# Attention phase: finer-grained waits and reordered issue across the Vector and Tensor engines (conditioning weights, latent projection, scores, output projection)

A Trainium2 kernel in raw Bass, reviewed for correctness before it was run.

## The reference

~~~python
import numpy as np
import jax
import jax.numpy as jnp
def _softmax(x, axis=-1):
    return jax.nn.softmax(x, axis=axis)
def _gelu(x):
    return jax.nn.gelu(x, approximate=True)
def _silu(x):
    return jax.nn.silu(x)
def _sigmoid(x):
    return jax.nn.sigmoid(x)
def _layernorm(x, axis=-1, eps=1e-05):
    m = jnp.mean(x, axis=axis, keepdims=True)
    v = jnp.var(x, axis=axis, keepdims=True)
    return (x - m) / jnp.sqrt(v + eps)
def _scatter_add(tgt, idx, src, axis=0):
    return tgt.at[idx].add(src)
def _segment_sum(src, seg, n):
    return jax.ops.segment_sum(src, seg, n)
kernel_name = 'mk_adaln_attn_ffn_d1_seqx_r4_6fad38'
def setup_inputs(seed: int=0):
    np.random.seed(seed)
    _w = jnp.asarray
    def _rec_inputs():
        import jax
        import jax.numpy as jnp
        _rk = jax.random.key(seed)
        x = -0.000125 + 0.9999 * jax.random.normal(jax.random.fold_in(_rk, 1), (64, 64, 512), jnp.float32)
        _lenS = 64 - jax.random.randint(jax.random.fold_in(_rk, 7), (64,), 0, max(1, 64 // 4) + 1, jnp.int32)
        _lenS2 = 64 - jax.random.randint(jax.random.fold_in(_rk, 8), (64,), 0, max(1, 64 // 4) + 1, jnp.int32)
        itok_B_0_7 = jax.random.randint(jax.random.fold_in(_rk, 11), (64,), 0, 8, jnp.int32)
        fside_8xS_0 = -0.00162727 + 0.0609077 * jax.random.normal(jax.random.fold_in(_rk, 12), (8, 64), jnp.float32)
        itok_B_0_6 = jax.random.randint(jax.random.fold_in(_rk, 13), (64,), 0, 7, jnp.int32)
        return (x, itok_B_0_7, fside_8xS_0, itok_B_0_6)
    x, itok_B_0_7, fside_8xS_0, itok_B_0_6 = _rec_inputs()
    def _L0_cond_setup():
        import jax, jax.numpy as jnp
        import numpy as np
        B, C, T = (64, 64, 512)
        D, N = (64, 8)
        key = jax.random.key(seed)
        k_x, k_s, k_w, k_b = jax.random.split(key, 4)
        scale = 1.0 / np.sqrt(C)
        x = jax.random.normal(k_x, (B, C, T), dtype=jnp.float32)
        subjects = jax.random.randint(k_s, (B,), 0, N, dtype=jnp.int64)
        weights = jax.random.normal(k_w, (N, C, D), dtype=jnp.float32) * scale
        bias = jax.random.normal(k_b, (N, D), dtype=jnp.float32) * scale
        return {'x': x, 'subjects': subjects, 'weights': weights, 'bias': bias}
    _L0_cond_all = _L0_cond_setup()
    _L0_cond_in = {k: v for k, v in _L0_cond_all.items() if k in ('weights',)}
    del _L0_cond_all
    def _L0_attn_setup():
        import jax, jax.numpy as jnp
        import numpy as np
        B, T, C = (2, 512, 512)
        NH, DH, DHR, L = (16, 128, 64, 128)
        BASE = 10000.0
        def _rope_tables(t, d):
            freq = jnp.arange(1, t + 1, dtype=jnp.float32)[:, None]
            pos = jnp.repeat(jnp.arange(d // 2, dtype=jnp.float32), 2)[None]
            theta = jnp.exp(-pos / d * jnp.log(BASE))
            return (jnp.cos(freq * theta), jnp.sin(freq * theta))
        def _rope(x, t_start=0):
            b, t, d = x.shape
            cos, sin = _rope_tables(t_start + t, d)
            cos, sin = (cos[t_start:t_start + t], sin[t_start:t_start + t])
            xf = x.astype(jnp.float32)
            xr = xf.reshape(b, t, d // 2, 2)
            rot = jnp.stack([-xr[..., 1], xr[..., 0]], axis=-1).reshape(b, t, d)
            return (xf * cos + rot * sin).astype(x.dtype)
        key = jax.random.key(seed)
        ks = jax.random.split(key, 13)
        s = 0.02
        return {'x': jax.random.normal(ks[0], (B, T, C), jnp.float32), 'WA': jax.random.normal(ks[1], (C, 2 * L), jnp.float32) * s, 'bA': jnp.zeros((2 * L,), jnp.float32), 'WB': jax.random.normal(ks[2], (2 * L, DHR), jnp.float32) * s, 'bB': jnp.zeros((DHR,), jnp.float32), 'WC': jax.random.normal(ks[3], (2 * L, DHR * NH), jnp.float32) * s, 'bC': jnp.zeros((DHR * NH,), jnp.float32), 'WUQ': jax.random.normal(ks[4], (L, NH * DH), jnp.float32) * s, 'WUK': jax.random.normal(ks[5], (L, NH * DH), jnp.float32) * s, 'WUV': jax.random.normal(ks[6], (L, NH * DH), jnp.float32) * s, 'WZ': jax.random.normal(ks[7], (NH * DH, C), jnp.float32) * s, 'bZ': jnp.zeros((C,), jnp.float32)}
    _L0_attn_all = _L0_attn_setup()
    _L0_attn_in = {k: v for k, v in _L0_attn_all.items() if k in ('WA', 'bA', 'WB', 'bB', 'WC', 'bC', 'WUQ', 'WUK', 'WUV', 'WZ', 'bZ')}
    del _L0_attn_all
    def _L0_cond2_setup():
        import jax, jax.numpy as jnp
        import numpy as np
        B, T, D_IN, D_OUT = (16, 512, 512, 512)
        N_ADAPTERS, RANK = (8, 16)
        key = jax.random.key(seed)
        k_x, k_w, k_a, k_b, k_s, k_idx = jax.random.split(key, 6)
        x = jax.random.normal(k_x, (B, T, D_IN), dtype=jnp.float32)
        W = jax.random.normal(k_w, (D_OUT, D_IN), dtype=jnp.float32) * (1.0 / np.sqrt(D_IN))
        A = jax.random.normal(k_a, (N_ADAPTERS, RANK, D_IN), dtype=jnp.float32) * 0.02
        Bm = jax.random.normal(k_b, (N_ADAPTERS, D_OUT, RANK), dtype=jnp.float32) * 0.02
        scalings = jnp.ones((N_ADAPTERS,), dtype=jnp.float32)
        adapter_idx = jax.random.randint(k_idx, (B,), 0, N_ADAPTERS, dtype=jnp.int32)
        return {'x': x, 'W': W, 'A': A, 'Bm': Bm, 'scalings': scalings, 'adapter_idx': adapter_idx}
    _L0_cond2_all = _L0_cond2_setup()
    _L0_cond2_in = {k: v for k, v in _L0_cond2_all.items() if k in ('W', 'A', 'Bm', 'scalings')}
    del _L0_cond2_all
    def _L0_ffn_setup():
        import jax, jax.numpy as jnp
        import numpy as np
        B, T, D, E, H = (4, 512, 512, 4, 2048)
        TOPK = 2
        CAPACITY_FACTOR = 1
        key = jax.random.key(seed)
        k0, k1, k2, k3 = jax.random.split(key, 4)
        x = jax.random.normal(k0, (B, T, D), dtype=jnp.float32)
        Wg = jax.random.normal(k1, (D, E), dtype=jnp.float32) * 0.02
        bg = jnp.zeros((E,), dtype=jnp.float32)
        W1 = jax.random.normal(k2, (E, D, H), dtype=jnp.float32) * (1.0 / np.sqrt(D))
        W2 = jax.random.normal(k3, (E, H, D), dtype=jnp.float32) * (1.0 / np.sqrt(H))
        return {'x': x, 'Wg': Wg, 'bg': bg, 'W1': W1, 'W2': W2}
    _L0_ffn_all = _L0_ffn_setup()
    _L0_ffn_in = {k: v for k, v in _L0_ffn_all.items() if k in ('Wg', 'bg', 'W1', 'W2')}
    del _L0_ffn_all
    return {'x': x, 'itok_B_0_7': itok_B_0_7, 'fside_8xS_0': fside_8xS_0, 'itok_B_0_6': itok_B_0_6, 'L0_cond_weights': _L0_cond_in['weights'], 'L0_attn_WA': _L0_attn_in['WA'], 'L0_attn_bA': _L0_attn_in['bA'], 'L0_attn_WB': _L0_attn_in['WB'], 'L0_attn_bB': _L0_attn_in['bB'], 'L0_attn_WC': _L0_attn_in['WC'], 'L0_attn_bC': _L0_attn_in['bC'], 'L0_attn_WUQ': _L0_attn_in['WUQ'], 'L0_attn_WUK': _L0_attn_in['WUK'], 'L0_attn_WUV': _L0_attn_in['WUV'], 'L0_attn_WZ': _L0_attn_in['WZ'], 'L0_attn_bZ': _L0_attn_in['bZ'], 'L0_cond2_W': _L0_cond2_in['W'], 'L0_cond2_A': _L0_cond2_in['A'], 'L0_cond2_Bm': _L0_cond2_in['Bm'], 'L0_cond2_scalings': _L0_cond2_in['scalings'], 'L0_ffn_Wg': _L0_ffn_in['Wg'], 'L0_ffn_bg': _L0_ffn_in['bg'], 'L0_ffn_W1': _L0_ffn_in['W1'], 'L0_ffn_W2': _L0_ffn_in['W2']}
def reference(x, itok_B_0_7, fside_8xS_0, itok_B_0_6, L0_cond_weights, L0_attn_WA, L0_attn_bA, L0_attn_WB, L0_attn_bB, L0_attn_WC, L0_attn_bC, L0_attn_WUQ, L0_attn_WUK, L0_attn_WUV, L0_attn_WZ, L0_attn_bZ, L0_cond2_W, L0_cond2_A, L0_cond2_Bm, L0_cond2_scalings, L0_ffn_Wg, L0_ffn_bg, L0_ffn_W1, L0_ffn_W2):
    import jax
    import jax.numpy as jnp
    def _L0_cond_ref(x, subjects, weights, bias):
        import jax, jax.numpy as jnp
        import numpy as np
        B, C, T = (64, 64, 512)
        D, N = (64, 8)
        w = weights[subjects]
        b = bias[subjects]
        out = jnp.einsum('bct,bcd->bdt', x, w)
        out = out + b[:, :, None]
        return out
    def _L0_attn_ref(x, WA, bA, WB, bB, WC, bC, WUQ, WUK, WUV, WZ, bZ):
        import jax, jax.numpy as jnp
        import numpy as np
        B, T, C = (2, 512, 512)
        NH, DH, DHR, L = (16, 128, 64, 128)
        BASE = 10000.0
        def _rope_tables(t, d):
            freq = jnp.arange(1, t + 1, dtype=jnp.float32)[:, None]
            pos = jnp.repeat(jnp.arange(d // 2, dtype=jnp.float32), 2)[None]
            theta = jnp.exp(-pos / d * jnp.log(BASE))
            return (jnp.cos(freq * theta), jnp.sin(freq * theta))
        def _rope(x, t_start=0):
            b, t, d = x.shape
            cos, sin = _rope_tables(t_start + t, d)
            cos, sin = (cos[t_start:t_start + t], sin[t_start:t_start + t])
            xf = x.astype(jnp.float32)
            xr = xf.reshape(b, t, d // 2, 2)
            rot = jnp.stack([-xr[..., 1], xr[..., 0]], axis=-1).reshape(b, t, d)
            return (xf * cos + rot * sin).astype(x.dtype)
        b, t, _ = x.shape
        h = x @ WA + bA
        kv_lat, q_lat = jnp.split(h, 2, axis=-1)
        kRt = _rope(h @ WB + bB, 0)
        qRt = _rope(h @ WC + bC, 0)
        qRt = qRt.reshape(b, t, NH, DHR).transpose(0, 2, 1, 3)
        q = (q_lat @ WUQ).reshape(b, t, NH, DH).transpose(0, 2, 1, 3)
        k = (kv_lat @ WUK).reshape(b, t, NH, DH).transpose(0, 2, 1, 3)
        v = (kv_lat @ WUV).reshape(b, t, NH, DH).transpose(0, 2, 1, 3)
        qf = jnp.concatenate([q, qRt], axis=-1)
        kf = jnp.concatenate([k, jnp.broadcast_to(kRt[:, None], (b, NH, t, DHR))], axis=-1)
        dk = DH + DHR
        scores = jnp.einsum('bhqd,bhkd->bhqk', qf.astype(jnp.float32), kf.astype(jnp.float32)) * dk ** (-0.5)
        causal = jnp.tril(jnp.ones((t, t), dtype=bool))
        scores = jnp.where(causal, scores, -jnp.inf)
        attn = jax.nn.softmax(scores, axis=-1)
        out = jnp.einsum('bhqk,bhkd->bhqd', attn, v.astype(jnp.float32)).astype(x.dtype)
        out = out.transpose(0, 2, 1, 3).reshape(b, t, NH * DH)
        return out @ WZ + bZ
    def _L0_cond2_ref(x, W, A, Bm, scalings, adapter_idx):
        import jax, jax.numpy as jnp
        import numpy as np
        B, T, D_IN, D_OUT = (16, 512, 512, 512)
        N_ADAPTERS, RANK = (8, 16)
        H = jnp.einsum('btd,od->bto', x, W)
        A_b = A[adapter_idx]
        B_b = Bm[adapter_idx]
        s_b = scalings[adapter_idx]
        xa = jnp.einsum('btd,brd->btr', x, A_b)
        delta = jnp.einsum('btr,bor->bto', xa, B_b)
        delta = jax.lax.stop_gradient(delta * s_b[:, None, None])
        return H + delta
    def _L0_ffn_ref(x, Wg, bg, W1, W2):
        import jax, jax.numpy as jnp
        import numpy as np
        B, T, D, E, H = (4, 512, 512, 4, 2048)
        TOPK = 2
        CAPACITY_FACTOR = 1
        Bq, Tq, Dq = x.shape
        N = Bq * Tq
        capacity = int(N * CAPACITY_FACTOR / E)
        flat_x = x.reshape(N, Dq)
        logits = flat_x @ Wg + bg
        top_vals, top_idx = jax.lax.top_k(logits, TOPK)
        sparse = jnp.full_like(logits, -jnp.inf)
        sparse = sparse.at[jnp.arange(N)[:, None], top_idx].set(top_vals)
        probs = jax.nn.softmax(sparse, axis=-1)
        out = jnp.zeros_like(flat_x)
        for i in range(E):
            assigned = (top_idx == i).any(axis=-1)
            score = jnp.where(assigned, probs[:, i], -jnp.inf)
            sel_p, sel_idx = jax.lax.top_k(score, capacity)
            p = jnp.where(jnp.isfinite(sel_p), sel_p, 0.0)[:, None]
            tok = flat_x[sel_idx]
            h = jax.nn.gelu(tok @ W1[i], approximate=False)
            y = h @ W2[i] * p
            out = out.at[sel_idx].add(y)
        return out.reshape(Bq, Tq, Dq)
    x = x + _L0_attn_ref(_L0_cond_ref(x, itok_B_0_7, L0_cond_weights, fside_8xS_0), L0_attn_WA, L0_attn_bA, L0_attn_WB, L0_attn_bB, L0_attn_WC, L0_attn_bC, L0_attn_WUQ, L0_attn_WUK, L0_attn_WUV, L0_attn_WZ, L0_attn_bZ)
    x = x + _L0_ffn_ref(_L0_cond2_ref(x, L0_cond2_W, L0_cond2_A, L0_cond2_Bm, L0_cond2_scalings, itok_B_0_6), L0_ffn_Wg, L0_ffn_bg, L0_ffn_W1, L0_ffn_W2)
    return x
_drawn_inputs = setup_inputs
def setup_inputs(seed=0):
    import zlib
    import numpy as np
    out = dict(_drawn_inputs(seed))
    spreads = {'L0_attn_bA': (0.0, 0.1),
     'L0_attn_bB': (0.0, 0.8),
     'L0_attn_bC': (0.0, 0.8),
     'L0_attn_bZ': (0.0, 0.1),
     'L0_cond2_scalings': (1.0, 0.553),
     'L0_ffn_bg': (0.0, 0.1)}
    factors = {'fside_8xS_0': 6.009,
     'L0_attn_WB': 6.441,
     'L0_attn_WC': 8.0,
     'L0_attn_WUQ': 8.0,
     'L0_attn_WUK': 6.575}
    for name, (base, spread) in spreads.items():
        noise = np.random.default_rng([zlib.crc32(name.encode()), seed]).standard_normal(out[name].shape)
        drawn = base * np.exp(spread * noise) if base else spread * noise
        out[name] = jnp.asarray(drawn.astype(out[name].dtype))
    for name, factor in factors.items():
        out[name] = (out[name] * factor).astype(out[name].dtype)
    return out
~~~

## The kernel before

This version passed the check below.

Parts that the change does not touch are left out, as marked.

~~~python
from contextlib import ExitStack
import numpy as np
import concourse.bass as bass
from concourse import mybir
F32 = mybir.dt.float32
F32R = mybir.dt.float32r
BF16 = mybir.dt.bfloat16
I32 = mybir.dt.int32
U32 = mybir.dt.uint32
ALU = mybir.AluOpType
ACT = mybir.ActivationFunctionType
AX = mybir.AxisListType.X
P = 128
B, C, T = 64, 64, 512
NSUB, NADAPT, RANK = 8, 8, 16
NH, DH, DR, L = 16, 128, 64, 128
SCALE = float(np.float32((DH + DR) ** -0.5))
MASKED = -1.0e30
TC = T // P
GB = 8
NG = B // GB
GT = GB * C
NPAIR = GT // P
NU = NH // 2
NTOK = B * C
NT = NTOK // P
NE, HID = 4, 2048
CAP = NTOK // NE
NCH = CAP // P
HC = HID // P
TRIALS = 15
TABLES = {
# ... lines 33 to 57 left out
def const_table(name):
    columns = const_columns()
    return np.concatenate([columns[n] for n in TABLES[name]], 1).astype(np.float32)
def split_product(nc, out, pairs, start=True, stop=True):
    last = None
    for n, ((ah, al), (bh, bl)) in enumerate(pairs):
        nc.tensor.matmul(out, ah, bh, start=start and n == 0, stop=False)
        nc.tensor.matmul(out, ah, bl, start=False, stop=False)
        last = nc.tensor.matmul(out, al, bh, start=False, stop=stop and n == len(pairs) - 1)
    return last
def absorb_weights(nc, K, A, W):
    HG = NH // 4
    with ExitStack() as ctx:
        def sb(name, shape, dt=F32):
            return ctx.enter_context(nc.sbuf_tensor(name, shape, dt))
        def bank(name):
            return ctx.enter_context(nc.psum_tensor(name, [P, 512], F32))
        def sem(name):
            return ctx.enter_context(nc.semaphore(name))
        up = {n: sb(f"up_{n}", [P, NH * DH]) for n in "qkv"}
        wz = sb("wz_raw", [P, NH, T])
        wa = sb("wa_raw", [P, TC, 2 * L])
        wc = sb("wc_raw", [P, 2, DR * NH])
# ... lines 81 to 98 left out
        def _(sp):
# ... lines 100 to 102 left out
            for i in range(HG):
                sp.dma_start(wz[:, 4 * i:4 * i + 4, :], wz_d[:, 4 * i:4 * i + 4, :]).then_inc(wz_in[i], 16)
            with nc.allow_non_contiguous_dma(reason="a few small vectors, once"):
                sp.dma_start(wa[:, :, :], A["WA"].rearrange("(c p) n -> p c n", p=P)).then_inc(small_in, 16)
# ... lines 107 to 119 left out
        SMALL = 16 * 13
        @block.scalar
        def _(act):
# ... lines 123 to 134 left out
            act.wait_ge(small_in, SMALL)
            nc.scalar.copy(W["WAh"][:, :, :], wa[:, :, :]).then_inc(s_hi, 1)
            nc.scalar.copy(W["WCh"][:, :, :], wc[:, :, :]).then_inc(s_hi, 1)
            nc.scalar.copy(W["WBh"][:, :, :, :],
                           wb[:, :, :].unsqueeze(2).to_broadcast([P, 2, 2, DR])).then_inc(s_hi, 1)
        @block.gpsimd
        def _(pool):
            nc.gpsimd.memset(K["wblk"][:, :, :], 0.0).then_inc(zeroed, 1)
            nc.gpsimd.memset(K["qrope"][:, :, :, :], 0.0).then_inc(zeroed, 1)
            pool.wait_ge(s_hi, 1)
            nc.gpsimd.tensor_tensor(W["WAl"][:, :, :], wa[:, :, :], W["WAh"][:, :, :].bitcast(F32),
                                    ALU.subtract).then_inc(s_lo, 1)
            pool.wait_ge(s_hi, 2)
# ... lines 148 to 174 left out
        def _(pe):
# ... lines 176 to 187 left out
            for i in range(HG):
# ... lines 189 to 195 left out
                for j in range(4):
                    cols = slice(j * P, (j + 1) * P)
                    last = nc.tensor.matmul(bank_a[:, cols], upT["q"][:, s, cols], upT["k"][:, s, cols],
                                            start=True, stop=True)
                last.then_inc(a_mm, 1)
                pe.wait_ge(t_ev["v"], i + 1)
                pe.wait_ge(wz_in[i], 16)
                for j in range(4):
                    if i >= 1:
                        pe.wait_ge(m_lo, 4 * (i - 1) + j + 1)
                    nc.tensor.matmul(bank_m[j][:, :], upT["v"][:, s, j * P:(j + 1) * P], wz[:, 4 * i + j, :],
                                     start=True, stop=True).then_inc(m_mm, 1)
def attention(nc, K, A, W, out):
    with ExitStack() as ctx:
        def sb(name, shape, dt=F32):
            return ctx.enter_context(nc.sbuf_tensor(name, shape, dt))
        def bank(name):
            return ctx.enter_context(nc.psum_tensor(name, [P, 512], F32))
        def sem(name):
            return ctx.enter_context(nc.semaphore(name))
        x_cond = sb("x_cond", [P, NPAIR, T])
        x_res = sb("x_res", [P, NPAIR, T])
        cond_h, cond_l = sb("cond_h", [P, TC, GT], F32R), sb("cond_l", [P, TC, GT], F32R)
        lat32 = sb("lat32", [P, 2, GT])
        lat_h, lat_l = sb("lat_h", [P, 2, GT], F32R), sb("lat_l", [P, 2, GT], F32R)
# ... lines 221 to 237 left out
        bank_o = [bank(f"bank_o{t}") for t in range(NPAIR)]
        names = """x_in xres_in xres_biased x2_out wblk_ready bias_sel_ready bias_mm bias_ev cond_mm cond_ev cond_hi
            cond_lo_even cond_lo_odd lat_mm lat_ev lat_hi lat_lo kb_mm kvt_mm kvt_ev raw_ev swap_ev cos_ev sin_ev rope_done
            qc_mm qn0_mm qn1_mm qn0_ev qn1_ev score_mm score_ev max_ev sub_ev exp_ev sum_ev inv_ev prob_ev pt_mm pt_ev
            mixe_mm mixo_mm mixe_hi mixo_hi mixe_lo mixo_lo wz_mm x2_ev""".split()
        S = {n: sem("at_" + n) for n in names}
# ... lines 244 to 246 left out
        NR = NU + 1
# ... lines 248 to 253 left out
        def _(sp):
# ... lines 255 to 257 left out
            def body(g, more):
                if more:
                    sp.wait_ge(S["cond_mm"], g * TC + TC)
                    sp.dma_start(x_cond[:, :, :], x_d[g + 1]).then_inc(S["x_in"], 16)
                for t in range(NPAIR):
# ... lines 263 to 269 left out
        def _(pool):
# ... lines 271 to 275 left out
            def cond_lo(g):
                for c in range(0, TC, 2):
                    pool.wait_ge(S["cond_hi"], g * TC + c + 1)
                    nc.gpsimd.tensor_tensor(cond_l[:, c, :], cond32[0][:, :], cond_h[:, c, :].bitcast(F32),
                                            ALU.subtract).then_inc(S["cond_lo_even"], 1)
            def rope_cos(r, cos, first=False):
                pool.wait_ge(S["raw_ev"], r + 1)
                if not first:
                    pool.wait_ge(S["rope_done"], r)
                v = raw[:, :].rearrange("p (b t) -> p b t", b=GB)
                nc.gpsimd.tensor_tensor(by_cos[:, :].rearrange("p (b t) -> p b t", b=GB), v,
                                        cos.unsqueeze(1).to_broadcast([P, GB, C]), ALU.mult).then_inc(S["cos_ev"], 1)
            def q_rope_cos(g, u):
                rope_cos(g * NR + 1 + u, K.parts["cosq"][:, u * C:(u + 1) * C])
            def first():
                bias_rows(0)
                cond_lo(0)
                rope_cos(0, K.parts["cosk"], first=True)
            def body(g, more):
                q_rope_cos(g, 0)
                for u in range(NU):
                    if u + 1 < NU:
                        q_rope_cos(g, u + 1)
                    elif more:
                        pool.wait_ge(S["rope_done"], g * NR + NR)
                        bias_rows(g + 1)
                    pool.wait_ge(S["inv_ev"], g * NU + u + 1)
# ... lines 303 to 311 left out
                if more:
                    cond_lo(g + 1)
                    rope_cos((g + 1) * NR, K.parts["cosk"])
            over_groups(pool, first, body)
        @block.scalar
        def _(act):
# ... lines 318 to 320 left out
            def cond_hi(g, c):
                act.wait_ge(S["cond_ev"], g * TC + c + 1)
                nc.scalar.copy(cond_h[:, c, :], cond32[c % 2][:, :]).then_inc(S["cond_hi"], 1)
            def latent(g, i):
                act.wait_ge(S["lat_mm"], g * 2 + i + 1)
                nc.scalar.activation(lat32[:, i, :], (bank_a, bank_s)[i][:, :], ACT.Identity,
                                     bias=K["bA"][:, i:i + 1]).then_inc(S["lat_ev"], 1)
# ... lines 328 to 339 left out
            def q_rope_raw(g, u):
                rope_raw(g * NR + 1 + u, S["qc_mm"], g * NU + u + 1, bank_a, K["bC"][:, u:u + 1])
            def q_nope_evac(g, u, h):
                act.wait_ge(S[f"qn{h}_mm"], g * NU + u + 1)
# ... lines 344 to 349 left out
            def mix_hi(g, u):
                for j, (k, bk) in enumerate((("mixe", bank_b), ("mixo", bank_d))):
                    act.wait_ge(S[k + "_mm"], g * NU + u + 1)
                    nc.scalar.copy(mix_h[:, u % 2, :, :, j, :].rearrange("p h n t -> p n h t"),
                                   bk[:, :].rearrange("p (n h t) -> p n h t", n=NPAIR, h=2)
                                   ).then_inc(S[k + "_hi"], 1)
            def first():
# ... lines 357 to 363 left out
            def body(g, more):
# ... lines 365 to 376 left out
                    if u + 1 < NU:
                        q_nope_evac(g, u + 1, 1)
                    if u >= 1:
                        mix_hi(g, u - 1)
                if more:
                    bias_evac(g + 1)
                prob_transposed(g, NU - 1)
                if more:
                    cond_hi(g + 1, 0)
                mix_hi(g, NU - 1)
                if more:
                    for c in range(1, TC):
                        cond_hi(g + 1, c)
                    latent(g + 1, 0)
                    latent(g + 1, 1)
                    kv_tokens(g + 1)
                    rope_raw((g + 1) * NR, S["kb_mm"], g + 2, bank_d, K["bB"][:, 0:1])
            over_groups(act, first, body)
        @block.vector
        def _(dve):
            COND_BANK = (bank_d, bank_s, bank_a, bank_s)
            def group_inputs(g):
                for j in range(GB):
                    h, n = j % 2, j // 2
                    rows = slice(h * C, (h + 1) * C)
                    s = dve.value_load(K["subj"][0:1, bass.ds(g * GB + j, 1)], min_val=0, max_val=NSUB - 1)
                    nc.vector.tensor_copy(K["wblk"][rows, n, rows], K["wsub"][rows, bass.ds(s, 1), :].squeeze(1)
                                          ).then_inc(S["wblk_ready"], 1)
            def cond_evac(g, c, first=False):
                dve.wait_ge(S["bias_ev"], g + 1)
                dve.wait_ge(S["cond_mm"], g * TC + c + 1)
                if not first or c >= 2:
                    dve.wait_ge(S[("cond_lo_even", "cond_lo_odd")[c % 2]], g * (TC // 2) + c // 2)
                nc.vector.tensor_tensor(cond32[c % 2][:, :], COND_BANK[c][:, :], bias_bc[:, :],
                                        ALU.add).then_inc(S["cond_ev"], 1)
            def cond_lo(g, c):
                dve.wait_ge(S["cond_hi"], g * TC + c + 1)
                nc.vector.tensor_tensor(cond_l[:, c, :], cond32[1][:, :], cond_h[:, c, :].bitcast(F32),
                                        ALU.subtract).then_inc(S["cond_lo_odd"], 1)
            def latent_lo(g, i):
                dve.wait_ge(S["lat_hi"], g * 2 + i + 1)
                nc.vector.tensor_tensor(lat_l[:, i, :], lat32[:, i, :], lat_h[:, i, :].bitcast(F32),
                                        ALU.subtract).then_inc(S["lat_lo"], 1)
            def rope_sin(r, sin, first=False):
# ... lines 421 to 427 left out
                if not first:
                    dve.wait_ge(S["rope_done"], r)
                nc.vector.tensor_tensor(by_sin[:, :].rearrange("p (b t) -> p b t", b=GB),
                                        swapped[:, :].rearrange("p (b t) -> p b t", b=GB),
                                        sin.unsqueeze(1).to_broadcast([P, GB, C]), ALU.mult).then_inc(S["sin_ev"], 1)
            def q_rope_sin(g, u):
                rope_sin(g * NR + 1 + u, K.parts["sinq"][:, u * C:(u + 1) * C])
            def rope_add_keys(r):
                dve.wait_ge(S["cos_ev"], r + 1)
                dve.wait_ge(S["sin_ev"], r + 1)
                nc.vector.tensor_tensor(k_rope[:, :], by_cos[:, :], by_sin[:, :], ALU.add).then_inc(S["rope_done"], 1)
            def rope_add_queries(r):
                dve.wait_ge(S["cos_ev"], r + 1)
                dve.wait_ge(S["sin_ev"], r + 1)
                for h in range(2):
                    rows = slice(h * DR, (h + 1) * DR)
                    last = nc.vector.tensor_tensor(q_rope[rows, :, h, :],
                                                   by_cos[rows, :].rearrange("p (b t) -> p b t", b=GB),
                                                   by_sin[rows, :].rearrange("p (b t) -> p b t", b=GB), ALU.add)
                last.then_inc(S["rope_done"], 1)
            def mix_lo(g, u):
                for j, (k, bk) in enumerate((("mixe", bank_b), ("mixo", bank_d))):
                    view = mix_h[:, u % 2, :, :, j, :].rearrange("p h n t -> p n h t")
                    dve.wait_ge(S[k + "_hi"], g * NU + u + 1)
                    nc.vector.tensor_tensor(mix_l[:, u % 2, :, :, j, :].rearrange("p h n t -> p n h t"),
                                            bk[:, :].rearrange("p (n h t) -> p n h t", n=NPAIR, h=2),
                                            view.bitcast(F32), ALU.subtract).then_inc(S[k + "_lo"], 1)
            def per_batch(row):
# ... lines 456 to 480 left out
            def x2_tile(g, t):
                dve.wait_ge(S["xres_biased"], g * NPAIR + t + 1)
                dve.wait_ge(S["wz_mm"], g * NPAIR + t + 1)
                nc.vector.tensor_tensor(x_res[:, t, :], bank_o[t][:, :], x_res[:, t, :],
                                        ALU.add).then_inc(S["x2_ev"], 1)
            def head(g, prev=None):
                rope_sin(g * NR, K.parts["sink"], first=prev is None)
                rope_add_keys(g * NR)
                q_rope_sin(g, 0)
                rope_add_queries(g * NR + 1)
                if prev is not None:
                    for t in range(NPAIR - 1):
                        x2_tile(prev, t)
                q_rope_sin(g, 1)
                score_in(g, 0)
                rope_add_queries(g * NR + 2)
                less_max(g, 0)
                softmax_sum(g, 0)
                if prev is not None:
                    x2_tile(prev, NPAIR - 1)
            def first():
                group_inputs(0)
                for c in range(TC):
                    cond_evac(0, c, first=True)
                    if c % 2:
                        cond_lo(0, c)
                latent_lo(0, 0)
                latent_lo(0, 1)
                head(0)
            def body(g, more):
                for u in range(1, NU):
                    score_in(g, u)
                    less_max(g, u)
                    if u + 1 < NU:
                        q_rope_sin(g, u + 1)
                    softmax_sum(g, u)
                    if u + 1 < NU:
                        rope_add_queries(g * NR + u + 2)
                    mix_lo(g, u - 1)
                    if u == 1 and more:
                        dve.wait_ge(S["cond_mm"], g * TC + TC)
                        group_inputs(g + 1)
                if more:
                    cond_evac(g + 1, 0)
                mix_lo(g, NU - 1)
                if more:
                    cond_evac(g + 1, 1)
                    cond_evac(g + 1, 2)
                    cond_lo(g + 1, 1)
                    cond_evac(g + 1, 3)
                    cond_lo(g + 1, 3)
                    latent_lo(g + 1, 0)
                    latent_lo(g + 1, 1)
                    head(g + 1, prev=g)
                else:
                    for t in range(NPAIR):
                        x2_tile(g, t)
            over_groups(dve, first, body)
        @block.tensor
        def _(pe):
            def wz(g, u, t):
                if t == 0:
                    pe.wait_ge(S["mixe_lo"], g * NU + u + 1)
                    pe.wait_ge(S["mixo_lo"], g * NU + u + 1)
                pairs = [((mix_h[:, u % 2, h, t, :, :].rearrange("p j t -> p (j t)"),
                           mix_l[:, u % 2, h, t, :, :].rearrange("p j t -> p (j t)")),
                          (W["Mh"][:, 2 * u + h, :], W["Ml"][:, 2 * u + h, :])) for h in range(2)]
                last = split_product(nc, bank_o[t][:, :], pairs, start=u == 0, stop=u == NU - 1)
                if u == NU - 1:
                    last.then_inc(S["wz_mm"], 1)
            def bias_rows(g):
                pe.wait_ge(S["bias_sel_ready"], g + 1)
                nc.tensor.matmul(bank_s[:, :], K.parts["ones"][0:NSUB, :], bias_sel[:, :, :].rearrange("n b d -> n (b d)"),
                                 start=True, stop=True).then_inc(S["bias_mm"], 1)
            def cond(g, c, bk):
                if c == 0:
                    pe.wait_ge(S["x_in"], g * 16 + 16)
                    pe.wait_ge(S["wblk_ready"], g * GB + GB)
                for n in range(NPAIR):
                    last = nc.tensor.matmul(bk[:, n * P:(n + 1) * P], x_cond[:, n, c * P:(c + 1) * P],
                                            K["wblk"][:, n, :], start=True, stop=True)
                last.then_inc(S["cond_mm"], 1)
            def latent(g, i, bk):
                pe.wait_ge(S["cond_lo_even"], (g + 1) * (TC // 2))
                pe.wait_ge(S["cond_lo_odd"], (g + 1) * (TC // 2))
                split_product(nc, bk[:, :], [((W["WAh"][:, c, i * L:(i + 1) * L], W["WAl"][:, c, i * L:(i + 1) * L]),
                                              (cond_h[:, c, :], cond_l[:, c, :])) for c in range(TC)]
                              ).then_inc(S["lat_mm"], 1)
            def kv_tokens(g):
                pe.wait_ge(S["lat_ev"], g * 2 + 1)
                for n in range(NPAIR):
                    last = nc.tensor.transpose(bank_b[:, n * P:(n + 1) * P], lat32[:, 0, n * P:(n + 1) * P], K.parts["ident"])
                last.then_inc(S["kvt_mm"], 1)
            def rope_keys(g):
                pe.wait_ge(S["lat_lo"], g * 2 + 2)
                split_product(nc, bank_d[:, :], [((W["WBh"][:, i, :, :].rearrange("p j d -> p (j d)"),
                                                   W["WBl"][:, i, :, :].rearrange("p j d -> p (j d)")),
                                                  (lat_h[:, i, :], lat_l[:, i, :])) for i in range(2)]
                              ).then_inc(S["kb_mm"], 1)
            def q_rope_mm(g, u):
                cols = slice(u * P, (u + 1) * P)
                split_product(nc, bank_a[:, :], [((W["WCh"][:, i, cols], W["WCl"][:, i, cols]),
                                                  (lat_h[:, i, :], lat_l[:, i, :])) for i in range(2)]
                              ).then_inc(S["qc_mm"], 1)
            def q_nope_mm(g, u, h):
                cols = slice((2 * u + h) * P, (2 * u + h + 1) * P)
                split_product(nc, (bank_b, bank_d)[h][:, :], [((W["Ah"][:, cols], W["Al"][:, cols]),
                                                               (lat_h[:, 1, :], lat_l[:, 1, :]))]
                              ).then_inc(S[f"qn{h}_mm"], 1)
            def scores(g, u):
                pe.wait_ge(S["qn0_ev"], g * NU + u + 1)
                pe.wait_ge(S["qn1_ev"], g * NU + u + 1)
                pe.wait_ge(S["rope_done"], g * NR + u + 2)
                if u:
                    pe.wait_ge(S["score_ev"], g * NU + u)
                for b in range(GB):
                    cols = slice(b * C, (b + 1) * C)
                    nc.tensor.matmul(bank_s[:, cols], q_nope[:, b, :, :].rearrange("p h t -> p (h t)"),
                                     lat32[:, 0, cols], start=True, stop=False)
                    last = nc.tensor.matmul(bank_s[:, cols], q_rope[:, b, :, :].rearrange("p h t -> p (h t)"),
                                            k_rope[:, cols], start=False, stop=True)
                last.then_inc(S["score_mm"], 1)
            def prob_transpose(g, u):
                pe.wait_ge(S["prob_ev"], g * NU + u + 1)
                for n in range(NPAIR):
                    last = nc.tensor.transpose(bank_a[:, n * P:(n + 1) * P],
                                               prob[:, u % 2, 2 * n:2 * n + 2, :].rearrange("p j k -> p (j k)"),
                                               K.parts["ident"])
                last.then_inc(S["pt_mm"], 1)
            def mix(g, u, j):
                rows = slice(j * C, (j + 1) * C)
                bk = (bank_b, bank_d)[j]
                pe.wait_ge(S["pt_ev"], g * NU + u + 1)
                for n in range(NPAIR):
                    last = nc.tensor.matmul(bk[:, n * P:(n + 1) * P], kv_tok[rows, n, :], probT[rows, n, :],
                                            start=True, stop=True)
                last.then_inc(S[("mixe_mm", "mixo_mm")[j]], 1)
            def first():
                bias_rows(0)
                cond(0, 0, bank_d)
                pe.wait_ge(S["bias_ev"], 1)
                cond(0, 1, bank_s)
                cond(0, 2, bank_a)
                pe.wait_ge(S["cond_ev"], 2)
                cond(0, 3, bank_s)
                latent(0, 0, bank_a)
                latent(0, 1, bank_s)
                kv_tokens(0)
                head(0)
            def head(g, prev=None):
                rope_keys(g)
                q_rope_mm(g, 0)
                pe.wait_ge(S["kvt_ev"], g + 1)
                q_nope_mm(g, 0, 0)
                pe.wait_ge(S["raw_ev"], g * NR + 1)
                q_nope_mm(g, 0, 1)
                if prev is not None:
                    wz(prev, NU - 1, 2)
                pe.wait_ge(S["raw_ev"], g * NR + 2)
                q_rope_mm(g, 1)
                scores(g, 0)
                q_nope_mm(g, 1, 0)
                if prev is not None:
                    wz(prev, NU - 1, 3)
                q_nope_mm(g, 1, 1)
            def body(g, more):
                for u in range(1, NU):
                    scores(g, u)
                    if u + 1 < NU:
                        pe.wait_ge(S["raw_ev"], g * NR + u + 2)
                        if u >= 2:
                            pe.wait_ge(S["pt_ev"], g * NU + u - 1)
                        q_rope_mm(g, u + 1)
                    if u >= 2:
                        wz(g, u - 2, 0)
                    if u + 1 < NU:
                        if u >= 2:
                            pe.wait_ge(S["mixe_lo"], g * NU + u - 1)
                        q_nope_mm(g, u + 1, 0)
                    if u >= 1:
                        if u + 1 < NU:
                            pe.wait_ge(S["raw_ev"], g * NR + u + 3)
                        else:
                            pe.wait_ge(S["pt_ev"], g * NU + u - 1)
                        prob_transpose(g, u - 1)
                    if u + 1 < NU:
                        if u >= 2:
                            pe.wait_ge(S["mixo_lo"], g * NU + u - 1)
                        q_nope_mm(g, u + 1, 1)
                    if u >= 2:
                        wz(g, u - 2, 1)
                    if u >= 1:
                        if u + 1 < NU:
# ... lines 674 to 682 left out
                    if u >= 2:
                        wz(g, u - 2, 2)
                        wz(g, u - 2, 3)
                n = g * NU + NU
                g1 = g + 1
                pe.wait_ge(S["score_ev"], n)
                if more:
                    bias_rows(g1)
                wz(g, NU - 2, 0)
                pe.wait_ge(S["pt_ev"], n - 1)
                prob_transpose(g, NU - 1)
                pe.wait_ge(S["mixo_lo"], n - 1)
                if more:
                    cond(g1, 0, bank_d)
                wz(g, NU - 2, 1)
                pe.wait_ge(S["mixe_lo"], n - 1)
                mix(g, NU - 1, 0)
                if more:
                    pe.wait_ge(S["cond_ev"], g1 * TC + 1)
                mix(g, NU - 1, 1)
                if more:
                    pe.wait_ge(S["bias_ev"], g1 + 1)
                    cond(g1, 1, bank_s)
                    pe.wait_ge(S["pt_ev"], n)
                    cond(g1, 2, bank_a)
                wz(g, NU - 2, 2)
                if more:
                    pe.wait_ge(S["cond_ev"], g1 * TC + 2)
                    cond(g1, 3, bank_s)
                wz(g, NU - 2, 3)
                wz(g, NU - 1, 0)
                if more:
                    latent(g1, 0, bank_a)
                    latent(g1, 1, bank_s)
                wz(g, NU - 1, 1)
                if more:
                    kv_tokens(g1)
                    head(g1, prev=g)
                else:
                    wz(g, NU - 1, 2)
                    wz(g, NU - 1, 3)
            over_groups(pe, first, body)
EARLY = 2
SLOTS = NG - EARLY
def slot_of(g):
    return g % 2 if g < EARLY + 2 else g - EARLY
def routing(nc, K, A, x2, flat, R):
    with ExitStack() as ctx:
        def sb(name, shape, dt=F32):
            return ctx.enter_context(nc.sbuf_tensor(name, shape, dt))
        def bank(name):
            return ctx.enter_context(nc.psum_tensor(name, [P, 512], F32))
        def sem(name):
            return ctx.enter_context(nc.semaphore(name))
        NR = NADAPT * RANK
        EJ = NE * NT
        load_table(nc, ctx, K, "route")
        c = K.parts
        NV = 5
        raw = sb("routing_raw", [P, TC * T + T + TC * NR])
        w_raw = raw[:, 0:TC * T].rearrange("p (c n) -> p c n", c=TC)
        a_raw = raw[:, TC * T:TC * T + T]
# ... lines 745 to 751 left out
        WTh, WTl = sb("WTh", [P, TC, T], F32R), sb("WTl", [P, TC, T], F32R)
        ATh, ATl = sb("ATh", [P, TC, NR], F32R), sb("ATl", [P, TC, NR], F32R)
        BTh, BTl = sb("BTh", [NR, T], F32R), sb("BTl", [NR, T], F32R)
        WG = sb("WG", [P, TC + 1, 2, NE], F32R)
        logitT = sb("logitT", [2 * NE, GT])
        x_in_sb = sb("x_in_sb", [P, 2, NPAIR, T])
        xTh, xTl = sb("xTh", [P, SLOTS, TC, GT], F32R), sb("xTl", [P, SLOTS, TC, GT], F32R)
        low32 = sb("low32", [NR, GT])
        lowh, lowl = sb("lowh", [NR, SLOTS, GT], F32R), sb("lowl", [NR, SLOTS, GT], F32R)
        flat_sb = sb("flat_sb", [P, 4, T])
        logit = sb("logit", [P, NT, NE])
# ... lines 763 to 791 left out
        LQ, LBUF = NT // 2, 4
# ... lines 793 to 799 left out
        S = {n: sem("rt_" + n) for n in names}
# ... lines 801 to 825 left out
        A_IN = 16 * (TC + 3 + NADAPT)
        @block.gpsimd
        def _(pool):
            pool.wait_ge(S["hi_ready"], 1)
            for e in range(NE):
                mine = slice(e * NT, (e + 1) * NT)
                nc.gpsimd.tensor_tensor(row[:, mine, :, :], is_hi[:, mine, :].unsqueeze(2).to_broadcast([P, NT, NV, NCH]),
                                        value[:, mine, :].unsqueeze(3).to_broadcast([P, NT, NV, NCH]),
                                        ALU.mult).then_inc(S["row_ready"], 1)
        @block.scalar
        def _(act):
            def copy(out, bk, ready, count, done):
                act.wait_ge(S[ready], count)
                nc.scalar.copy(out, bk).then_inc(S[done], 1)
            for i in range(TC):
                copy(WTh[:, i, :], bank_t[i][:, :], "wt_mm", i + 1, "wt_hi")
# ... lines 842 to 875 left out
        def _(dve):
            v = nc.vector
            steps = [0]
            def link(instruction):
                steps[0] += 1
                instruction.then_inc(S["chain"], 1)
                dve.wait_ge(S["chain"], steps[0])
            def low_part(out, bk, hi, ready, count, done):
                dve.wait_ge(S[ready], count)
                v.tensor_tensor(out, bk, hi.bitcast(F32), ALU.subtract).then_inc(S[done], 1)
            for i in range(TC):
                low_part(WTl[:, i, :], bank_t[i][:, :], WTh[:, i, :], "wt_hi", i + 1, "wt_lo")
# ... lines 888 to 895 left out
            def front(g):
# ... lines 897 to 900 left out
                v.tensor_tensor(low32[:, :].rearrange("p (b t) -> p b t", b=GB),
                                bank_x[:, :].rearrange("p (b t) -> p b t", b=GB),
                                lora_sel[:, g * GB:(g + 1) * GB].unsqueeze(2).to_broadcast([NR, GB, C]),
                                ALU.mult).then_inc(S["low_ev"], 1)
                dve.wait_ge(S["low_hi"], g + 1)
# ... lines 906 to 1040 left out
        def _(pe):
# ... lines 1042 to 1061 left out
            def front(g):
# ... lines 1063 to 1078 left out
                for i in range(TC):
                    pe.wait_ge(S["xt_lo"], g * TC + i + 1)
                    last = split_product(nc, bank_x[:, :], [((ATh[:, i, :], ATl[:, i, :]),
                                                             (xTh[:, s, i, :], xTl[:, s, i, :]))],
                                         start=i == 0, stop=i == TC - 1)
# ... lines 1084 to 1086 left out
            def operands(g, t):
                s, cols = slot_of(g), slice(t * P, (t + 1) * P)
                return [(xTh[:, s, i, cols], xTl[:, s, i, cols]) for i in range(TC)] + [(lowh[:, s, cols],
                                                                                         lowl[:, s, cols])]
            def logitsT(g):
                pe.wait_ge(S["low_lo"], g + 1)
# ... lines 1093 to 1097 left out
                for i, part in enumerate(parts):
                    for j in range(2):
                        last = nc.tensor.matmul(bank_l[0:2 * NE, :], WG[:, i, :, :].rearrange("p j e -> p (j e)"),
                                                part[j], start=i == j == 0, stop=i == TC and j == 1)
                last.then_inc(S["lgt_mm"], 1)
            def logits(g):
# ... lines 1104 to 1108 left out
            def project(g, t):
# ... lines 1110 to 1113 left out
                weights = [(WTh[:, i, :], WTl[:, i, :]) for i in range(TC)] + [(BTh[:, :], BTl[:, :])]
                split_product(nc, bank_f[n % 2][:, :], list(zip(operands(g, t), weights))).then_inc(S["fl_mm"], 1)
            front(0)
            for g in range(EARLY):
# ... lines 1118 to 1155 left out
            for e in range(NE):
# ... lines 1157 to 1159 left out
                for j in range(NT):
                    n = e * NT + j
                    if late and j == NT // 2:
                        project(*late.pop(0))
                    if j % LQ == 0:
# ... lines 1165 to 1168 left out
def experts(nc, K, A, out, flat, R):
    with ExitStack() as ctx:
        def sb(name, shape, dt=F32):
            return ctx.enter_context(nc.sbuf_tensor(name, shape, dt))
        def bank(name):
            return ctx.enter_context(nc.psum_tensor(name, [P, 512], F32))
        def sem(name):
            return ctx.enter_context(nc.semaphore(name))
        BT = 512
        CH = BT // P
        PER = CAP // BT
        NB = NE * PER
        PAIRS = HC // 2
# ... lines 1182 to 1197 left out
        S = {n: sem("ex_" + n) for n in names}
# ... lines 1199 to 1204 left out
        LOOP = (HC - 4) // 2
# ... lines 1206 to 1391 left out
        def _(pe):
            def hidden(n, k, b):
                pe.wait_ge(S["w1_lo"], n + 1)
                split_product(nc, bank_h[k][:, :], [((w1h[:, k, i, :], w1l[:, k, i, :]),
                                                     (xh[:, b % 2, i, :], xl[:, b % 2, i, :])) for i in range(TC)]
                              ).then_inc(S["h_mm"], 1)
            def spend(n, k, start=False, stop=False):
                pe.wait_ge(S["h_lo"], n + 1)
                pe.wait_ge(S["w2_lo"], n + 1)
                for c in range(CH):
                    cols = slice(c * P, (c + 1) * P)
                    last = split_product(nc, bank_y[c][:, :], [((hh[:, k, cols], hl[:, k, cols]),
                                                                (w2h[:, k, :], w2l[:, k, :]))], start=start, stop=stop)
# ... lines 1405 to 1454 left out
def load_table(nc, ctx, K, name):
    K[name] = ctx.enter_context(nc.sbuf_tensor(f"table_{name}", [P, sum(TABLES[name].values())], F32))
# ... lines 1457 to 1460 left out
def block_program(nc, A, out):
    with ExitStack() as ctx:
        K = Kept()
        K.parts = {}
        load_table(nc, ctx, K, "always")
        with ExitStack() as early:
            def eb(name, shape, dt=F32):
                return early.enter_context(nc.sbuf_tensor(name, shape, dt))
# ... lines 1469 to 1472 left out
            W = dict(WAh=eb("WAh", [P, TC, 2 * L], F32R), WAl=eb("WAl", [P, TC, 2 * L], F32R),
# ... lines 1474 to 1479 left out
        flat = nc.dram_tensor("flat_dram", (NTOK, T), F32, kind="Internal").ap()
        R = dict(token=ctx.enter_context(nc.sbuf_tensor("slot_token", [P, NE * NCH], I32)),
                 gate=ctx.enter_context(nc.sbuf_tensor("slot_gate", [P, NE * NCH], F32)))
        routing(nc, K, A, out, flat, R)
        experts(nc, K, A, out, flat, R)
_INS = {'x': 'x', 'subj': 'itok_B_0_7', 'fside': 'fside_8xS_0', 'adapt': 'itok_B_0_6', 'cond_weights': 'L0_cond_weights',
# ... lines 1486 to 1489 left out
def kernel(**inputs):
# ... lines 1491 to 1495 left out
    args = {name[3:-5]: nc.dram_tensor(name, a.shape, mybir.dt.from_np(a.dtype), kind="ExternalInput").ap()
            for name, a in arrays.items()}
    out = nc.dram_tensor("out_0_dram", (B, C, T), F32, kind="ExternalOutput").ap()
# ... lines 1499 to 1502 left out
~~~

## The change

The change trims stalls at the group boundaries of the attention phase. The gathers of the next group's conditioning weights are spread over the head-pair loop instead of being issued in one burst. The latent projection starts on each chunk as soon as that chunk's low part is ready, and the no-position half of the scores runs before the wait for the rotary half. Output-projection matmuls move behind work on the critical path, to fill the Tensor engine while other engines catch up.

~~~diff
--- before.py
+++ after.py
@@ -394,10 +394,10 @@
             over_groups(act, first, body)
         @block.vector
         def _(dve):
             COND_BANK = (bank_d, bank_s, bank_a, bank_s)
-            def group_inputs(g):
-                for j in range(GB):
+            def group_inputs(g, batches):
+                for j in batches:
                     h, n = j % 2, j // 2
                     rows = slice(h * C, (h + 1) * C)
                     s = dve.value_load(K["subj"][0:1, bass.ds(g * GB + j, 1)], min_val=0, max_val=NSUB - 1)
                     nc.vector.tensor_copy(K["wblk"][rows, n, rows], K["wsub"][rows, bass.ds(s, 1), :].squeeze(1)
@@ -498,9 +498,9 @@
                 softmax_sum(g, 0)
                 if prev is not None:
                     x2_tile(prev, NPAIR - 1)
             def first():
-                group_inputs(0)
+                group_inputs(0, range(GB))
                 for c in range(TC):
                     cond_evac(0, c, first=True)
                     if c % 2:
                         cond_lo(0, c)
@@ -516,11 +516,13 @@
                     softmax_sum(g, u)
                     if u + 1 < NU:
                         rope_add_queries(g * NR + u + 2)
                     mix_lo(g, u - 1)
-                    if u == 1 and more:
-                        dve.wait_ge(S["cond_mm"], g * TC + TC)
-                        group_inputs(g + 1)
+                    if more:
+                        if u == 1:
+                            dve.wait_ge(S["cond_mm"], g * TC + TC)
+                            group_inputs(g + 1, (0, ))
+                        group_inputs(g + 1, (u, ))
                 if more:
                     cond_evac(g + 1, 0)
                 mix_lo(g, NU - 1)
                 if more:
@@ -560,13 +562,15 @@
                     last = nc.tensor.matmul(bk[:, n * P:(n + 1) * P], x_cond[:, n, c * P:(c + 1) * P],
                                             K["wblk"][:, n, :], start=True, stop=True)
                 last.then_inc(S["cond_mm"], 1)
             def latent(g, i, bk):
-                pe.wait_ge(S["cond_lo_even"], (g + 1) * (TC // 2))
-                pe.wait_ge(S["cond_lo_odd"], (g + 1) * (TC // 2))
-                split_product(nc, bk[:, :], [((W["WAh"][:, c, i * L:(i + 1) * L], W["WAl"][:, c, i * L:(i + 1) * L]),
-                                              (cond_h[:, c, :], cond_l[:, c, :])) for c in range(TC)]
-                              ).then_inc(S["lat_mm"], 1)
+                for c in range(TC):
+                    pe.wait_ge(S[("cond_lo_even", "cond_lo_odd")[c % 2]], g * (TC // 2) + c // 2 + 1)
+                    last = split_product(nc, bk[:, :], [((W["WAh"][:, c, i * L:(i + 1) * L],
+                                                          W["WAl"][:, c, i * L:(i + 1) * L]),
+                                                         (cond_h[:, c, :], cond_l[:, c, :]))],
+                                         start=c == 0, stop=c == TC - 1)
+                last.then_inc(S["lat_mm"], 1)
             def kv_tokens(g):
                 pe.wait_ge(S["lat_ev"], g * 2 + 1)
                 for n in range(NPAIR):
                     last = nc.tensor.transpose(bank_b[:, n * P:(n + 1) * P], lat32[:, 0, n * P:(n + 1) * P], K.parts["ident"])
@@ -589,15 +593,17 @@
                               ).then_inc(S[f"qn{h}_mm"], 1)
             def scores(g, u):
                 pe.wait_ge(S["qn0_ev"], g * NU + u + 1)
                 pe.wait_ge(S["qn1_ev"], g * NU + u + 1)
-                pe.wait_ge(S["rope_done"], g * NR + u + 2)
                 if u:
                     pe.wait_ge(S["score_ev"], g * NU + u)
                 for b in range(GB):
                     cols = slice(b * C, (b + 1) * C)
                     nc.tensor.matmul(bank_s[:, cols], q_nope[:, b, :, :].rearrange("p h t -> p (h t)"),
                                      lat32[:, 0, cols], start=True, stop=False)
+                pe.wait_ge(S["rope_done"], g * NR + u + 2)
+                for b in range(GB):
+                    cols = slice(b * C, (b + 1) * C)
                     last = nc.tensor.matmul(bank_s[:, cols], q_rope[:, b, :, :].rearrange("p h t -> p (h t)"),
                                             k_rope[:, cols], start=False, stop=True)
                 last.then_inc(S["score_mm"], 1)
             def prob_transpose(g, u):
@@ -639,11 +645,11 @@
                 pe.wait_ge(S["raw_ev"], g * NR + 2)
                 q_rope_mm(g, 1)
                 scores(g, 0)
                 q_nope_mm(g, 1, 0)
+                q_nope_mm(g, 1, 1)
                 if prev is not None:
                     wz(prev, NU - 1, 3)
-                q_nope_mm(g, 1, 1)
             def body(g, more):
                 for u in range(1, NU):
                     scores(g, u)
                     if u + 1 < NU:
@@ -709,12 +715,12 @@
                 if more:
                     pe.wait_ge(S["cond_ev"], g1 * TC + 2)
                     cond(g1, 3, bank_s)
                 wz(g, NU - 2, 3)
-                wz(g, NU - 1, 0)
                 if more:
                     latent(g1, 0, bank_a)
                     latent(g1, 1, bank_s)
+                wz(g, NU - 1, 0)
                 wz(g, NU - 1, 1)
                 if more:
                     kv_tokens(g1)
                     head(g1, prev=g)
~~~

## The check

The check is the build for the chip, then a run in the instruction-level simulator with its race detector on. The run must end, and the outputs must be finite and agree with the reference within bounds. The ways it can end:

A. it passes
B. a data race: two accesses to the same memory (SBUF, PSUM or DRAM) that nothing orders, a PSUM bank conflict among them
C. a semaphore race: a wait that different increments can meet, or an increment or clear that is not ordered with a wait and can change what the wait sees
D. deadlock or hang: instructions wait on each other for ever, whether the build finds the cycle, the simulator stops, or the run times out
E. NaN or inf turns up in an output or on the way
F. wrong values: finite, but they differ from the reference by more than the check allows
G. a read of memory that was never written or still holds another tile's data, or an access out of bounds
H. the build refuses the kernel: no space, an operand or instruction that the hardware rules do not allow, or a check of the builder such as low-precision accumulation
I. the chip stops the program with an error

## The review, before the run

**Latent projection, `bank_a` (least trusted).** `COND_BANK = (bank_d, bank_s, bank_a, bank_s)`, so conditioning chunk 2 sits in `bank_a` until Vector's `cond_evac(g, 2)` has read it. `latent(g, 0, bank_a)` then writes the same bank.

The old code waited for both `cond_lo_even` and `cond_lo_odd` to reach `(g + 1) * (TC // 2)` before its first matmul. That implied chunk 2 had been evacuated, since its low part is computed after `cond_ev`.

The new first wait, at c=0, is `cond_lo_even >= 2g + 1`. That covers chunk 0 only, and the `start=True` matmul goes straight into `bank_a`.

Looking for another order between the two in `first()`: Tensor issues `cond(0, 2, bank_a)`, waits `cond_ev >= 2` (chunks 0 and 1), issues `cond(0, 3, bank_s)`, then `latent(0, 0, bank_a)`. Chunk 2's evacuation is `cond_ev` 3, and nothing on Tensor waits for it before the write.

On Vector, `cond_evac(0, 2)` itself waits `cond_lo_even >= 1`. The same Pool increment therefore releases both the reader and the overwriter of `bank_a`. In `first()`, `cond_lo(0, 1)` also stands in front of the read. This is an unordered write against a read on one bank, probably close in time.

In `body` the hole repeats. `cond_ev >= g1*TC + 2` still covers only two chunks, and `wz(g, NU-2, 3)` has no wait. Vector issues `cond_evac(g+1, 2)` before `cond_lo(g+1, 1)`, so the c=1 wait would cover it, but the c=0 matmuls have already been issued.

`latent(g, 1, bank_s)` is safe: the c=3 wait of `latent(g, 0)` proves chunk 3 was evacuated.

**Scores, `bank_s` written-bits.** The old loop opened and closed each 64-column group before the next. The new one issues eight `start=True` matmuls, then eight with `start=False`. The Trainium skill's PSUM page says that a start matmul clears the written-bits of the whole 2 KiB bank on the quadrants it writes. The start for b=7 therefore leaves only columns 448–511 marked. The rotary matmuls for b=0..6 overwrite the no-position product, and only b=7 adds. Seven of eight batches lose the main score term. On a chip, by that page, the values stay finite but wrong, and they would reach the softmax and later the routing. This is a second fault, later in the run than the first latent.

**Scores, other hazards.** At u=0, `bank_s` held latent 1. `rope_keys` waits `lat_lo >= 2g + 2`, which follows its evacuation. For u>0, `score_ev` is still waited. `rope_done` still precedes every read of `q_rope` and `k_rope`. Safe.

**`wblk`.** u=1 writes batches 0 and 1, and u=2..7 write one each: eight increments per group. `cond` waits `g * GB + GB`. The `cond_mm >= g*TC + TC` wait precedes all of them in Vector order. No overwrite in flight, no lost count.

**Latent counts.** Waits are even 2g+1, odd 2g+1, even 2g+2, odd 2g+2. Pool produces chunks 0, 2 and Vector 1, 3 in that order. The operands are ready, and only the destination is unprotected. `start`/`stop` still form one group, with one `lat_mm` increment.

**Moved `wz(g, NU-1, 0)`.** It still precedes `kv_tokens` and `rope_keys`, so its `mixe_lo`/`mixo_lo` waits still protect `bank_b` and `bank_d`. `mix_lo(g, NU-1)` does not depend on the latents. No cycle.

**Moved `q_nope_mm(g, 1, 1)`.** `scores(g, 0)` has already waited `qn1_ev`, so `bank_d` is free. Safe.

**Build.** Shapes, dtypes and tensor allocations are unchanged; the diff adds no operand form.

The `bank_a` conflict occurs in the first group, before any scores matmul, so the race detector should speak before the output comparison.

A 2%, B 69%, C 1%, D 1%, E 1%, F 22%, G 2%, H 1%, I 1%
Forecast: B

## The result

The version failed with a data race.

~~~text
PsumBankConflict: PSUM bank conflict (core 0): DVE READ(bank_a) and the earlier PE WRITE(bank_a) both use PSUM bank 0, partitions 0-31, and nothing orders them: the earlier instruction is PE instruction #100 and engine DVE is only synchronized with PE instructions through #93. Two engines may not access one 2048-byte PSUM bank within the same 32-partition quadrant at the same time, reads included and whether or not their bytes overlap (here partitions 0-127 on PE and 0-127 on DVE): the bank is one single-ported RAM per partition and the hardware does not arbitrate. On trn2 the NEFF runs to completion and NRT reports TRAINIUM_NC_ERROR_TYPE_PSUM_COLLISION (NRT_EXEC_COMPLETED_WITH_ERR, code 1004), a colliding read can return corrupted data and a colliding Activation or DVE write is mostly dropped; measured for every pairing of a PE write, an Activation read or write and a DVE read or write in one block, clean across quadrants and across banks. Order the two with a semaphore wait, or put them on different banks. (neuron-cc's scheduler fences such pairs, in a pass concourse does not run; Tile serializes the accesses to each PSUM bank.)
Prior Instruction I-1912 :  PE Matmult out=[dt.float32@bank_a_set:[[512, 128], [1, 512]]] in=[dt.float32r@cond_h_set:[[2048, 128], [1, 512]], dt.float32r@WAl_set:[[1024, 128], [1, 128]]] start_tensor_calc=False stop_tensor_calc=False tile_size=(128, 128) tile_position=(0, 0) 
Current Instruction I-1116 : DVE TensorTensor wait:S[at_cond_lo_even]>=1 out=[dt.float32@rope_raw_set:[[512, 128], [1, 512]]] in=[dt.float32@bank_a_set:[[512, 128], [1, 512]], dt.float32@rope_cos_set:[[512, 128], [1, 512]]] op=AluOpType.add  update:S[at_cond_ev]++1
~~~

## The repair

A later version passed the same check. Against the failing version:

~~~diff
--- before.py
+++ after.py
@@ -557,18 +557,20 @@
             def cond(g, c, bk):
                 if c == 0:
                     pe.wait_ge(S["x_in"], g * 16 + 16)
                     pe.wait_ge(S["wblk_ready"], g * GB + GB)
                 for n in range(NPAIR):
                     last = nc.tensor.matmul(bk[:, n * P:(n + 1) * P], x_cond[:, n, c * P:(c + 1) * P],
                                             K["wblk"][:, n, :], start=True, stop=True)
                 last.then_inc(S["cond_mm"], 1)
             def latent(g, i, bk):
+                if i == 0:
+                    pe.wait_ge(S["cond_ev"], g * TC + 3)
                 for c in range(TC):
                     pe.wait_ge(S[("cond_lo_even", "cond_lo_odd")[c % 2]], g * (TC // 2) + c // 2 + 1)
                     last = split_product(nc, bk[:, :], [((W["WAh"][:, c, i * L:(i + 1) * L],
                                                           W["WAl"][:, c, i * L:(i + 1) * L]),
                                                          (cond_h[:, c, :], cond_l[:, c, :]))],
                                          start=c == 0, stop=c == TC - 1)
                 last.then_inc(S["lat_mm"], 1)
             def kv_tokens(g):
                 pe.wait_ge(S["lat_ev"], g * 2 + 1)
@@ -593,24 +595,24 @@
                               ).then_inc(S[f"qn{h}_mm"], 1)
             def scores(g, u):
                 pe.wait_ge(S["qn0_ev"], g * NU + u + 1)
                 pe.wait_ge(S["qn1_ev"], g * NU + u + 1)
                 if u:
                     pe.wait_ge(S["score_ev"], g * NU + u)
                 for b in range(GB):
                     cols = slice(b * C, (b + 1) * C)
                     nc.tensor.matmul(bank_s[:, cols], q_nope[:, b, :, :].rearrange("p h t -> p (h t)"),
-                                     lat32[:, 0, cols], start=True, stop=False)
+                                     lat32[:, 0, cols], start=b == 0, stop=False)
                 pe.wait_ge(S["rope_done"], g * NR + u + 2)
                 for b in range(GB):
                     cols = slice(b * C, (b + 1) * C)
                     last = nc.tensor.matmul(bank_s[:, cols], q_rope[:, b, :, :].rearrange("p h t -> p (h t)"),
-                                            k_rope[:, cols], start=False, stop=True)
+                                            k_rope[:, cols], start=False, stop=b == GB - 1)
                 last.then_inc(S["score_mm"], 1)
             def prob_transpose(g, u):
                 pe.wait_ge(S["prob_ev"], g * NU + u + 1)
                 for n in range(NPAIR):
                     last = nc.tensor.transpose(bank_a[:, n * P:(n + 1) * P],
                                                prob[:, u % 2, 2 * n:2 * n + 2, :].rearrange("p j k -> p (j k)"),
                                                K.parts["ident"])
                 last.then_inc(S["pt_mm"], 1)
             def mix(g, u, j):
~~~

## Which parts matter

Each of these was run through the same check:

- only the part of the repair at lines 602 to 602 (from `lat32[:, 0, cols], start=True, stop=False)`) of the failing version: failed with a data race, as before
- only the part of the repair at lines 607 to 607 (from `k_rope[:, cols], start=False, stop=True)`) of the failing version: failed with a data race, as before
- the repair without its part at lines 566 to 566 (from `for c in range(TC):`) of the failing version: failed with a data race, as before

## Why

The fault is in `latent`, which lost its proof that `bank_a` had been read.

`COND_BANK = (bank_d, bank_s, bank_a, bank_s)` puts conditioning chunk 2 in `bank_a`, and `latent(g, 0, bank_a)` then overwrites that bank. The old `latent` waited for `cond_lo_even` and `cond_lo_odd` to reach `(g + 1) * (TC // 2)` before its first matmul. Those values include chunk 2's low part. That part needs chunk 2's `cond_hi`, and `cond_hi` needs the `cond_ev` raised when Vector finishes reading `bank_a`. The operand wait therefore also protected the destination, without saying so.

The new code waits per chunk, with `g * (TC // 2) + c // 2 + 1`. For g=0, c=0 that is `cond_lo_even >= 1`, which concerns chunk 0 only. In `first()` the highest `cond_ev` value that Tensor has waited for by then is 2, while the evacuation of chunk 2 is `cond_ev` 3.

The Vector instruction in the message waits for `at_cond_lo_even >= 1`. In `cond_evac` that value is `g * (TC // 2) + c // 2` with g=0, c=2, so it is `cond_evac(0, 2)`. Reader and overwriter wait for the same Pool increment.

The PE instruction reads `WAl` and `cond_h`, which is the third product of a `split_product` in `latent`. The numbers agree. If #93 is the last matmul of `cond(0, 2, bank_a)` and only matmuls are numbered, then #94 to #97 are `cond(0, 3, bank_s)`. In that case #98 to #100 are the three c=0 products of `latent(0, 0, bank_a)`. Vector knows of PE through #93 because `cond_evac` waits for `cond_mm` 3.

In `first()` the c=1 products are exposed too. Their wait, `cond_lo_odd >= 1`, is met by Vector's `cond_lo(0, 1)`, which stands before `cond_evac(0, 2)`. The c=2 wait is the first that implies the evacuation. In `body`, Vector puts `cond_evac(g + 1, 2)` before `cond_lo(g + 1, 1)`, so by the code only c=0 is exposed there.

The repair adds `if i == 0:` and `pe.wait_ge(S["cond_ev"], g * TC + 3)`. That increment is attached to the very read of `bank_a`, so the write now follows the read. This is a cure, and it needs no more than the evacuation: chunk 2's high and low parts may still be pending. It adds no cycle, because chunk 2's evacuation depends on nothing in `latent`. `latent(g, 1, bank_s)` needs no such wait, since the c=3 wait of the first call implies that chunk 3 has left `bank_s`.

The runs of parts agree. The repair without this wait fails with a data race as before, and so does either `scores` edit alone. The wait alone was not run.

The two edits in `scores` have nothing to do with the message. They address a separate defect. The new order issued eight `start=True` matmuls into `bank_s` before any of the `start=False` ones. The Trainium skill's page on PSUM says each start clears the written-bits of the whole bank on the quadrants it writes. Only b=7 would then add, and b=0 to 6 would lose their first product. `start=b == 0` leaves one clear, after which the other columns overwrite once and then add. By that page the stop flag has no observable effect on hardware.

No run reached a comparison with that defect alone, so its failure in the check is inferred. Whether the checker needs the changed stop flag is not settled.

The spread `group_inputs` and the moved `wz` and `q_nope_mm` calls are kept in the passing version. Putting `wz(g, NU - 1, 0)` back in front of the latents would not order the banks. Its `mixe_lo` and `mixo_lo` waits are met by `mix_lo(g, NU - 1)`, which Vector issues before `cond_evac(g + 1, 2)`.

## On a chip

The race can show there, depending on timing. By the Trainium skill's page on PSUM and the tool message, a Tensor write and a Vector read in one bank and quadrant at the same time raise `PSUM_COLLISION`, the run ends with status 1004, and the read can return wrong data. By the code, even without an exact overlap the read could pick up partial latent sums in place of conditioning chunk 2.

## The review in hindsight

The review was right in letter and in place. The deciding step was to ask what the removed wait had proved about the destination as well as about the operands: "That implied chunk 2 had been evacuated, since its low part is computed after `cond_ev`." It then put numbers on both sides, with `cond_ev` 2 waited against 3 needed, and saw that one Pool increment "releases both the reader and the overwriter of `bank_a`". The tool message shows exactly that wait on the Vector instruction.

It also saw that `cond_lo(0, 1)` stands before the read in `first()`, so the c=1 wait does not help there, whereas in `body` it does.

The written-bits defect in `scores` was found as well. It was placed second because it comes later in the run, and the repair's two `scores` edits match it. No real flaw shows in the evidence.

## What to carry to other kernels

When a wait for all inputs is split into waits per piece, list everything the old wait proved, including that the output bank had been emptied, and give each lost proof its own wait. Compare the semaphore value that releases the reader of a bank with the one that releases its next writer; if they are the same increment, those waits do not order the two, and some other wait must. When accumulation groups that share a PSUM bank and quadrant are open together, check that they use disjoint columns and that no matmul after the first one issued there carries the start flag while they are open, because a start clears the written-bits of the whole bank on its quadrants.
